# Two conditioned low-rank expert layers with top-two routing over 1024 tokens

A Trainium2 kernel in raw Bass, and a series of changes to it. Each change is traced through the code, then its result is given.

The kernel gives each engine one hand-ordered program and joins the programs with semaphores. PE transposes tokens and weights into PSUM banks in the order listed in `FILLS`; ACT copies out the high part and counts it in `hi_ready`, DVE subtracts to get the low part and counts it in `lo_ready`, and plain copies count in `emptied`. Weight products such as `M1`, `Q` and `c1BP` are formed first, so that each layer's router logits and low-rank activations come from a few matmuls per token tile. `gate` on DVE picks the top two experts with `Exp` from ACT, handing over through `shifted_ready` and `exp_ready` in numbered order. PE then adds the routed products onto the transposed tokens in PSUM, ACT and DVE copy the eight tiles out, and SP stores them.

## The inputs

The reference program's inputs, by name, type and shape:

~~~text
x: float32 [32, 32, 512]
itok_B_3_7: int32 [32]
itok_B_0_7: int32 [32]
L0_cond_A: float32 [8, 512, 16]
L0_cond_B: float32 [8, 16, 512]
L0_ffn_W_base: float32 [512, 512]
L0_ffn_b_base: float32 [512]
L0_ffn_W_router: float32 [8, 512]
L0_ffn_A: float32 [8, 16, 512]
L0_ffn_B: float32 [8, 512, 16]
L1_cond_W: float32 [512, 512]
L1_cond_Wr: float32 [8, 512]
L1_cond_A: float32 [8, 16, 512]
L1_cond_B: float32 [8, 512, 16]
L1_ffn_A: float32 [4, 16, 512]
L1_ffn_B: float32 [4, 512, 16]
L1_ffn_Wr: float32 [4, 512]
~~~

## The kernel

This version passes the check below.

~~~python
from contextlib import ExitStack
import concourse.bass as bass
from concourse import mybir
P = 128
F32 = mybir.dt.float32
I32 = mybir.dt.int32
F32R = mybir.dt.float32r
BF16 = mybir.dt.bfloat16
ALU = mybir.AluOpType
ACT = mybir.ActivationFunctionType
AX_X = mybir.AxisListType.X
L0_SCALE = 32.0 / 16.0
L1_SCALE = 32.0 / 16.0
FFN_SCALE = 16.0 / 16.0 ** 0.5
LANG_BIAS = 5.0
TOP_K = 2.0
LEAST = 2.0 ** -126
def adaln_ffn_two_layers(nc, x, ids0, ids1, c0A, c0B, f0W, f0b, f0Wr, f0A, f0B, c1W, c1Wr, c1A, c1B, f1A, f1B, f1Wr, out):
    NB, S, D = x.shape
    N = NB * S
    TILES = N // P
    HALF = TILES // 2
    C = D // P
    E, R = c0B.shape[0], c0B.shape[1]
    ER = E * R
    E4 = f1A.shape[0]
    ER4 = E4 * R
    NPP = ER4 + E4
    N0 = ER + E
    NQ = ER + E + NPP
    TPB = 2
    GROUPS = [range(0, 4), range(4, 6), range(6, 8)]
    HALVES = [range(0, HALF), range(HALF, TILES)]
    assert ER == P and 2 * ER4 == P and D == 4 * P and TPB * NQ <= 512 and TILES == 8
    FILLS = [["c0B", "x3", "small", "x5", "a0", "f1B", "b0", "b1", "b2", "m2"],
             ["x0", "f0A", "x4", "x7", "c1A", "a1", "m0", "m1"],
             ["x1", "fW0"], ["x2", "fW1"], ["fW2", "x6"], ["fW3", "f0B"]]
    COPIED = ["f0A", "small", "f0B", "c1A", "f1B", "b0", "b1", "b2"]
    SPLITS = ["c0B", "x0", "x1", "x2", "x3", "fW0", "c0A", "fW1", "fW2", "fW3", "H0", "M1", "x4", "x5", "x6", "x7", "f0B", "a0", "H1", "f1B", "a1", "m0",
              "m1", "m2"]
    with ExitStack() as ctx:
        def sb(name, shape, dt=F32):
            return ctx.enter_context(nc.sbuf_tensor(name, shape, dt))
        def bank(name):
            return ctx.enter_context(nc.psum_tensor(name, [P, 512], F32))
        def sem(name):
            return ctx.enter_context(nc.semaphore(name))
        def pair(name, shape):
            return sb(name + "_hi", shape, F32R), sb(name + "_lo", shape, F32R)
        x_sb = sb("x_sb", [P, TILES, D])
        c0B_sb = sb("c0B_sb", [P, D])
        c0A_sb = sb("c0A_sb", [P, E, C, R])
        f0W_sb = sb("f0W_sb", [P, C, D])
        f0A_sb = sb("f0A_sb", [P, D])
        f0Wr_sb = sb("f0Wr_sb", [E, D])
        f0b_sb = sb("f0b_sb", [C, P])
        f0B_sb = sb("f0B_sb", [P, E, C, R])
        c1W_sb = sb("c1W_sb", [P, C, D])
        c1Wr_sb = sb("c1Wr_sb", [E, D])
        c1A_sb = sb("c1A_sb", [P, D])
        c1B_sb = sb("c1B_sb", [P, E, C, R])
        pp_sb = sb("pp_sb", [NPP, D])
        f1B_sb = sb("f1B_sb", [P, E4, C, R])
        ids0_i = sb("ids0_i", [P, NB], I32)
        ids1_i = sb("ids1_i", [NB, 1], I32)
        c0A_er = sb("c0A_er", [P, C, E, R])
        f0B_er = sb("f0B_er", [P, C, E, R])
        c1B_er = sb("c1B_er", [P, C, E, R])
        f1B_er = sb("f1B_er", [P, C, E4, R])
        ident = sb("ident", [P, P])
        batch_of_token = sb("batch_of_token", [P, NB, S], BF16)
        part_i = sb("part_i", [P, 1], I32)
        part_f = sb("part_f", [P, 1])
        expert_i = sb("expert_i", [P, E], I32)
        expert_f = sb("expert_f", [P, E])
        at_least = sb("at_least", [P, E, E])
        ids0_f = sb("ids0_f", [P, NB])
        ids1_f = sb("ids1_f", [NB, 1])
        below = sb("below", [P, NB])
        mask0 = sb("mask0", [P, NB])
        lang_bias = sb("lang_bias", [P, E], BF16)
        c0BT = pair("c0BT", [P, C, ER])
        c0A_split = pair("c0A", [P, C, E, R])
        f0WT = pair("f0WT", [P, C, D])
        f0T_narrow = sb("f0T_narrow", [P, C, N0])
        M1 = pair("M1", [P, D])
        M1_narrow = sb("M1_narrow", [P, N0])
        f0BT = pair("f0BT", [P, D])
        bcol = sb("bcol", [P, C])
        ppT = sb("ppT", [P, C, NPP])
        Q = sb("Q", [P, C, NQ])
        c1BP = sb("c1BP", [P, NPP])
        f1BT_hi2 = sb("f1BT_hi2", [P, D], F32R)
        f1BT_lo = sb("f1BT_lo", [ER4, D], F32R)
        BT_full = sb("BT_full", [P, D])
        xT = sb("xT", [P, C, N])
        xTs = pair("xTs", [P, C, N])
        H_full = sb("H_full", [P, N])
        H = pair("H", [P, N])
        logits = sb("logits", [P, 2, HALF, E])
        top = sb("top", [P, 2, HALF])
        shifted = sb("shifted", [P, 2, HALF, E])
        expd = sb("expd", [P, 2, HALF, E])
        ahead = sb("ahead", [P, 2, HALF, E, E])
        before = sb("before", [P, 2, HALF, E, E], BF16)
        rank = sb("rank", [P, 2, HALF, E])
        picked = sb("picked", [P, 2, HALF, E])
        total = sb("total", [P, 2, HALF])
        inv = sb("inv", [P, 2, HALF])
        gated = sb("gated", [P, TILES, ER])
        gatedT = pair("gatedT", [P, N])
        gatedT1 = sb("gatedT1", [P, N])
        mixedT = sb("mixedT", [P, N], F32R)
        out_sb = sb("out_sb", [P, TILES, D])
        wide = [bank("w0"), bank("w1")]
        cbank = [bank(f"c{i}") for i in range(TILES // TPB)]
        tbank = [bank("t0"), bank("t1"), *cbank]
        ld = {k: sem("ld_" + k) for k in ("c0B", "x01", "x23", "xh1", "c0A", "f0W", "f0A", "small", "router", "ids",
                                          "f0B", "c1W", "c1A", "c1B", "f1B", "pp")}
        filled = [sem(f"filled{k}") for k in range(len(FILLS))]
        emptied = [sem(f"emptied{k}") for k in range(len(FILLS))]
        hi_ready = sem("hi_ready")
        lo_ready = sem("lo_ready")
        consts_made = sem("consts_made")
        repacked = sem("repacked")
        pool_step = sem("pool_step")
        setup_step = sem("setup_step")
        lang_ready = sem("lang_ready")
        h0_done = sem("h0_done")
        H_ready = sem("H_ready")
        m1_wide_done = sem("m1_wide_done")
        m1_narrow_done = sem("m1_narrow_done")
        log0_done = sem("log0_done")
        narrow_ready = sem("narrow_ready")
        qp_done = sem("qp_done")
        qp_ready = sem("qp_ready")
        bp_done = sem("bp_done")
        bp_ready = sem("bp_ready")
        xT_ready = sem("xT_ready")
        shifted_ready = sem("shifted_ready")
        exp_ready = sem("exp_ready")
        gated_ready = sem("gated_ready")
        x1T_done = sem("x1T_done")
        x1T_ready = sem("x1T_ready")
        log1_done = sem("log1_done")
        mid_done = sem("mid_done")
        y_done = sem("y_done")
        y_out = sem("y_out")
        tile6_out = sem("tile6_out")
        stored = sem("stored")
        dve_step = sem("dve_step")
        x_tok = x.rearrange("b s d -> (b s) d").rearrange("(i p) d -> p i d", p=P)
        out_tok = out.rearrange("b s d -> (b s) d").rearrange("(i p) d -> p i d", p=P)
        def er_rows(w):
            return w.rearrange("e r d -> (e r) d")
        def four_rows(w):
            return w.rearrange("e (p j) r -> p e (j r)", j=C)
        def o4(ap):
            return ap.rearrange("q (p j) -> q j p", j=C)
        def fill_bank(name):
            return next(k for k, fills in enumerate(FILLS) if name in fills)
        def fill_count(name):
            return FILLS[fill_bank(name)].index(name) + 1
        def copied_count(name):
            return sum(k in COPIED for k in FILLS[fill_bank(name)][:fill_count(name)])
        def split_count(name):
            return SPLITS.index(name) + 1
        def cols(ap, n, at=0):
            return ap[:, at:at + C * n].rearrange("p (c n) -> p c n", n=n)
        def tokens(tiles):
            return slice(tiles[0] * P, (tiles[-1] + 1) * P)
        def er(w, j):
            return w[:, j, :, :].rearrange("p e r -> p (e r)")
        def x1T_bank(h, j):
            return [cbank[2 * h], cbank[2 * h + 1], wide[0], wide[1]][j]
        def y_bank(i):
            return [*wide, *cbank[0:3], *wide, cbank[0]][i]
        WR_AT, B_AT, PP_AT = C * E, 2 * C * E, 2 * C * E + C
        block = ctx.enter_context(nc.Block())
        @block.sync
        def _(sp):
            sp.dma_start(c0B_sb[:, :], er_rows(c0B)).then_inc(ld["c0B"], 16)
            sp.dma_start(x_sb[:, 0:2, :], x_tok[:, 0:2, :]).then_inc(ld["x01"], 16)
            sp.dma_start(x_sb[:, 2:4, :], x_tok[:, 2:4, :]).then_inc(ld["x23"], 16)
            sp.dma_start(f0W_sb[:, :, :], f0W.rearrange("(k p) d -> p k d", p=P)).then_inc(ld["f0W"], 16)
            sp.dma_start(c0A_sb[:, :, :, :].rearrange("p e j r -> p e (j r)"), four_rows(c0A)).then_inc(ld["c0A"], 16)
            sp.dma_start(f0A_sb[:, :], er_rows(f0A)).then_inc(ld["f0A"], 16)
            sp.dma_start(c1Wr_sb[:, :], c1Wr).then_inc(ld["small"], 16)
            sp.dma_start(f0b_sb[:, :], f0b.rearrange("(c p) -> c p", p=P)).then_inc(ld["small"], 16)
            sp.dma_start(pp_sb[0:ER4, :], er_rows(f1A)).then_inc(ld["pp"], 16)
            sp.dma_start(pp_sb[ER4:NPP, :], f1Wr).then_inc(ld["pp"], 16)
            sp.dma_start(x_sb[:, HALF:TILES, :], x_tok[:, HALF:TILES, :]).then_inc(ld["xh1"], 16)
            sp.dma_start(c1W_sb[:, :, :], c1W.rearrange("(p j) d -> p j d", j=C)).then_inc(ld["c1W"], 16)
            sp.dma_start(f0B_sb[:, :, :, :].rearrange("p e j r -> p e (j r)"), four_rows(f0B)).then_inc(ld["f0B"], 16)
            sp.dma_start(c1A_sb[:, :], er_rows(c1A)).then_inc(ld["c1A"], 16)
            sp.dma_start(c1B_sb[:, :, :, :].rearrange("p e j r -> p e (j r)"), four_rows(c1B)).then_inc(ld["c1B"], 16)
            sp.dma_start(f1B_sb[:, :, :, :].rearrange("p e j r -> p e (j r)"), four_rows(f1B)).then_inc(ld["f1B"], 16)
            for i in range(TILES):
                if i == 6:
                    sp.wait_ge(tile6_out, 1)
                else:
                    sp.wait_ge(y_out, i + 1 if i < 6 else i)
                sp.dma_start(out_tok[:, i, :], out_sb[:, i, :]).then_inc(stored, 16)
            sp.wait_ge(stored, 16 * TILES)
        @block.gpsimd
        def _(pool):
            nc.gpsimd.memset(ident[:, :], 0.0).then_inc(pool_step, 1)
            pool.wait_ge(pool_step, 1)
            nc.gpsimd.affine_select(out=ident[:, :], in_=ident[:, :], compare_op=ALU.not_equal, fill=1.0, base=0,
                                    pattern=[[-1, P]], channel_multiplier=1).then_inc(consts_made, 1)
            nc.gpsimd.iota(part_i[:, :], pattern=[[0, 1]], base=0, channel_multiplier=1).then_inc(consts_made, 1)
            nc.gpsimd.iota(expert_i[:, :], pattern=[[1, E]], base=0, channel_multiplier=0).then_inc(consts_made, 1)
            nc.gpsimd.memset(at_least[:, :, :], 0.0).then_inc(pool_step, 1)
            pool.wait_ge(pool_step, 2)
            nc.gpsimd.affine_select(out=at_least[:, :, :], in_=at_least[:, :, :], compare_op=ALU.is_gt, fill=LEAST,
                                    base=0, pattern=[[1, E], [-1, E]], channel_multiplier=0).then_inc(consts_made, 1)
            def repack(k, src, dst):
                pool.wait_ge(ld[k], 16)
                nc.gpsimd.tensor_copy(dst[:, :, :, :], src[:, :, :, :].rearrange("p e j r -> p j e r")).then_inc(repacked, 1)
            def x_full(i):
                s = slice(i * P, (i + 1) * P)
                pool.wait_ge(lo_ready, split_count(f"x{i}"))
                nc.gpsimd.tensor_tensor(xT[:, :, s], xTs[0][:, :, s].bitcast(F32), xTs[1][:, :, s].bitcast(F32),
                                        ALU.add).then_inc(xT_ready, 1)
            repack("c0A", c0A_sb, c0A_er)
            for i in range(HALF):
                x_full(i)
            nc.gpsimd.memset(batch_of_token[:, :, :], 0.0).then_inc(pool_step, 1)
            pool.wait_ge(pool_step, 3)
            nc.gpsimd.affine_select(out=batch_of_token[:, :, :], in_=batch_of_token[:, :, :], compare_op=ALU.not_equal,
                                    fill=1.0, base=0, pattern=[[-1, NB], [0, S]],
                                    channel_multiplier=1).then_inc(consts_made, 1)
            repack("f0B", f0B_sb, f0B_er)
            repack("c1B", c1B_sb, c1B_er)
            repack("f1B", f1B_sb, f1B_er)
            for i in range(HALF, TILES):
                x_full(i)
        @block.scalar
        def _(act):
            act.dma_start(ids0_i[:, :], ids0.rearrange("(a b) -> a b", a=1).to_broadcast([P, NB])).then_inc(ld["ids"], 16)
            act.dma_start(ids1_i[:, :], ids1.rearrange("(b a) -> b a", a=1)).then_inc(ld["ids"], 16)
            act.dma_start(f0Wr_sb[:, :], f0Wr).then_inc(ld["router"], 16)
            exps_done = [0]
            def exps(e, tiles, slot=0):
                exps_done[0] += 1
                act.wait_ge(shifted_ready, exps_done[0])
                n = len(tiles)
                nc.scalar.activation(expd[:, slot, 0:n, 0:e], shifted[:, slot, 0:n, 0:e],
                                     ACT.Exp).then_inc(exp_ready, 1)
            def take(name):
                act.wait_ge(filled[fill_bank(name)], fill_count(name))
                return tbank[fill_bank(name)]
            def free(name, ins):
                ins.then_inc(emptied[fill_bank(name)], 1)
            def x_tile(i):
                t = take(f"x{i}")
                nc.scalar.copy(xTs[0][:, :, i * P:(i + 1) * P], cols(t, P)).then_inc(hi_ready, 1)
            def f0W_chunk(j):
                t = take(f"fW{j}")
                nc.scalar.copy(f0WT[0][:, j, :], t[:, :]).then_inc(hi_ready, 1)
            def H_half(h):
                s = tokens(HALVES[h])
                act.wait_ge(H_ready, h + 1)
                nc.scalar.copy(H[0][:, s], H_full[:, s]).then_inc(hi_ready, 1)
            def gated_T(name, tiles):
                t = take(name)
                nc.scalar.copy(gatedT[0][:, tokens(tiles)], t[:, 0:len(tiles) * P]).then_inc(hi_ready, 1)
            def mixed_T(name, tiles):
                t = take(name)
                nc.scalar.copy(mixedT[0:ER4, tokens(tiles)], t[0:ER4, 0:len(tiles) * P]).then_inc(hi_ready, 1)
            def gated_T1(name, tiles):
                t = take(name)
                free(name, nc.scalar.copy(gatedT1[:, tokens(tiles)], t[:, 0:len(tiles) * P]))
            def emit(i):
                act.wait_ge(y_done, i + 1)
                nc.scalar.copy(out_sb[:, i, :], y_bank(i)[:, :]).then_inc(y_out, 1)
            t = take("c0B")
            nc.scalar.copy(c0BT[0][:, :, :], cols(t, ER)).then_inc(hi_ready, 1)
            for i in range(HALF):
                x_tile(i)
            f0W_chunk(0)
            act.wait_ge(ld["c0A"], 16)
            nc.scalar.copy(c0A_split[0][:, :, :, :], c0A_sb[:, :, :, :].rearrange("p e j r -> p j e r")).then_inc(hi_ready, 1)
            for j in range(1, C):
                f0W_chunk(j)
            H_half(0)
            t = take("f0A")
            free("f0A", nc.scalar.copy(f0T_narrow[:, :, 0:ER], cols(t, ER)))
            t = take("small")
            nc.scalar.copy(f0T_narrow[:, :, ER:N0], cols(t, E))
            nc.scalar.copy(bcol[:, :], t[:, B_AT:PP_AT])
            nc.scalar.copy(ppT[:, :, :], cols(t, NPP, PP_AT))
            free("small", nc.scalar.copy(Q[:, :, ER:ER + E], cols(t, E, WR_AT)))
            act.wait_ge(m1_wide_done, 1)
            nc.scalar.copy(M1[0][:, :], wide[1][:, :]).then_inc(hi_ready, 1)
            act.wait_ge(m1_narrow_done, 1)
            nc.scalar.copy(M1_narrow[:, :], cbank[3][:, 0:N0]).then_inc(narrow_ready, 1)
            x_tile(4)
            x_tile(5)
            exps(E, HALVES[0])
            x_tile(6)
            x_tile(7)
            t = take("f0B")
            free("f0B", nc.scalar.activation(o4(BT_full[:, :]), cols(t, P), ACT.Copy, scale=L0_SCALE))
            act.wait_ge(emptied[fill_bank("f0B")], copied_count("f0B"))
            nc.scalar.copy(f0BT[0][:, :], BT_full[:, :]).then_inc(hi_ready, 1)
            act.wait_ge(qp_done, 1)
            nc.scalar.copy(Q[:, :, ER + E:NQ], cols(wide[1], NPP)).then_inc(qp_ready, 1)
            gated_T("a0", HALVES[0])
            H_half(1)
            t = take("c1A")
            free("c1A", nc.scalar.copy(Q[:, :, 0:ER], cols(t, ER)))
            act.wait_ge(bp_done, 1)
            nc.scalar.activation(c1BP[:, :], wide[0][:, 0:NPP], ACT.Copy, scale=L1_SCALE).then_inc(bp_ready, 1)
            act.wait_ge(lo_ready, split_count("f0B"))
            t = take("f1B")
            free("f1B", nc.scalar.activation(o4(BT_full[0:ER4, :]), cols(t[0:ER4, :], P), ACT.Copy, scale=FFN_SCALE))
            act.wait_ge(emptied[fill_bank("f1B")], copied_count("f1B"))
            nc.scalar.copy(f1BT_hi2[ER4:P, :], BT_full[0:ER4, :])
            nc.scalar.copy(f1BT_hi2[0:ER4, :], BT_full[0:ER4, :]).then_inc(hi_ready, 1)
            exps(E, HALVES[1])
            gated_T("a1", HALVES[1])
            exps(E, GROUPS[0])
            gated_T1("b0", GROUPS[0])
            exps(E4, GROUPS[0])
            exps(E, GROUPS[1])
            mixed_T("m0", GROUPS[0])
            gated_T1("b1", GROUPS[1])
            exps(E, GROUPS[2])
            emit(0)
            gated_T1("b2", GROUPS[2])
            exps(E4, GROUPS[1], 1)
            emit(1)
            emit(2)
            emit(3)
            exps(E4, GROUPS[2])
            mixed_T("m1", GROUPS[1])
            mixed_T("m2", GROUPS[2])
            emit(4)
            emit(5)
            emit(7)
        @block.vector
        def _(dve):
            steps = [0]
            gates_done = [0]
            def count(ins):
                steps[0] += 1
                ins.then_inc(dve_step, 1)
                return steps[0]
            def take(name):
                dve.wait_ge(filled[fill_bank(name)], fill_count(name))
                return tbank[fill_bank(name)]
            def free(name, ins):
                ins.then_inc(emptied[fill_bank(name)], 1)
            def low(name, lo, full, hi):
                dve.wait_ge(hi_ready, split_count(name))
                return nc.vector.tensor_tensor(lo, full, hi.bitcast(F32), ALU.subtract).then_inc(lo_ready, 1)
            def low_T(name, lo, hi, n, rows=P):
                t = tbank[fill_bank(name)]
                low(name, lo, cols(t[0:rows, :], n) if len(lo.shape) == 3 else t[0:rows, 0:n], hi)
            def x_tile(i):
                s = slice(i * P, (i + 1) * P)
                low_T(f"x{i}", xTs[1][:, :, s], xTs[0][:, :, s], P)
            def x_tiles(*tiles):
                for i in tiles:
                    yield
                    yield
                    x_tile(i)
            def f0W_low(j):
                low_T(f"fW{j}", f0WT[1][:, j, :], f0WT[0][:, j, :], D)
            def H_half(h):
                s = tokens(HALVES[h])
                nb = NB // 2
                dve.wait_ge(h0_done, h + 1)
                m = mask0[:, h * nb:(h + 1) * nb].unsqueeze(2).to_broadcast([P, nb, S])
                nc.vector.tensor_tensor(H_full[:, s].rearrange("p (b s) -> p b s", s=S),
                                        wide[0][:, :].rearrange("p (b s) -> p b s", s=S), m, ALU.mult).then_inc(H_ready, 1)
            def H_low(h):
                s = tokens(HALVES[h])
                low(f"H{h}", H[1][:, s], H_full[:, s], H[0][:, s])
            def interleave(*jobs):
                jobs = list(jobs)
                while jobs:
                    jobs = [job for job in jobs if next(job, "over") != "over"]
            def run(job, n):
                for _ in range(n):
                    next(job)
            def gate(slot, tiles, e, w, log_at, h_at):
                n = len(tiles)
                lg = logits[:, slot, 0:n, 0:e]
                ah = ahead[:, slot, 0:n, 0:e, 0:e]
                bf = before[:, slot, 0:n, 0:e, 0:e]
                sh = shifted[:, slot, 0:n, 0:e]
                ex = expd[:, slot, 0:n, 0:e]
                pk = picked[:, slot, 0:n, 0:e]
                tot = total[:, slot, 0:n]
                banks = [(k, cbank[tiles[k] // TPB][:, 0:TPB * w].rearrange("p (t n) -> p t n", n=w))
                         for k in range(0, n, TPB)]
                for k, b in banks:
                    at = count(nc.vector.tensor_copy(lg[:, k:k + TPB, :], b[:, :, log_at:log_at + e]))
                yield
                dve.wait_ge(dve_step, at)
                topped = count(nc.vector.tensor_reduce(top[:, slot, 0:n], lg, axis=AX_X, op=ALU.max))
                at = count(nc.vector.tensor_tensor(ah, lg.unsqueeze(2).to_broadcast([P, n, e, e]),
                                                   lg.unsqueeze(3).to_broadcast([P, n, e, e]), ALU.subtract))
                dve.wait_ge(dve_step, topped)
                nc.vector.tensor_tensor(sh, lg, top[:, slot, 0:n].unsqueeze(2).to_broadcast([P, n, e]),
                                        ALU.subtract).then_inc(shifted_ready, 1)
                yield
                dve.wait_ge(dve_step, at)
                at = count(nc.vector.tensor_tensor(bf, ah, at_least[:, 0:e, 0:e].unsqueeze(1).to_broadcast([P, n, e, e]),
                                                   ALU.is_ge))
                yield
                dve.wait_ge(dve_step, at)
                at = count(nc.vector.tensor_reduce(rank[:, slot, 0:n, 0:e], bf, axis=AX_X, op=ALU.add))
                yield
                gates_done[0] += 1
                dve.wait_ge(exp_ready, gates_done[0])
                dve.wait_ge(dve_step, at)
                at = count(nc.vector.scalar_tensor_tensor(out=pk, in0=rank[:, slot, 0:n, 0:e], scalar=TOP_K, in1=ex,
                                                          op0=ALU.is_lt, op1=ALU.mult))
                yield
                dve.wait_ge(dve_step, at)
                at = count(nc.vector.reduce_sum(tot, pk, axis=AX_X))
                yield
                dve.wait_ge(dve_step, at)
                at = count(nc.vector.reciprocal(inv[:, slot, 0:n], tot))
                yield
                dve.wait_ge(dve_step, at)
                for k in range(n):
                    b = banks[k // TPB][1]
                    last = nc.vector.scalar_tensor_tensor(
                        out=gated[:, tiles[k], 0:e * R].rearrange("p (e r) -> p e r", r=R),
                        in0=pk[:, k, :].unsqueeze(2).to_broadcast([P, e, R]), scalar=inv[:, slot, k:k + 1],
                        in1=b[:, k % TPB, h_at:h_at + e * R].rearrange("p (e r) -> p e r", r=R),
                        op0=ALU.mult, op1=ALU.mult)
                last.then_inc(gated_ready, 1)
            def x1T_half(h):
                s = tokens(HALVES[h])
                dve.wait_ge(xT_ready, HALF * (h + 1))
                for j in range(C):
                    dve.wait_ge(x1T_done, h * C + j + 1)
                    nc.vector.scalar_tensor_tensor(out=xT[:, j, s], in0=x1T_bank(h, j)[:, :], scalar=bcol[:, j:j + 1],
                                                   in1=xT[:, j, s], op0=ALU.add, op1=ALU.add).then_inc(x1T_ready, 1)
                    yield
            def gated_low(name, tiles):
                s = tokens(tiles)
                low_T(name, gatedT[1][:, s], gatedT[0][:, s], len(tiles) * P)
            def mixed_low(name, tiles):
                s = tokens(tiles)
                low_T(name, mixedT[ER4:P, s], mixedT[0:ER4, s], len(tiles) * P, ER4)
            def gate0(h):
                dve.wait_ge(log0_done, h + 1)
                yield from gate(0, HALVES[h], E, N0, ER, 0)
            def gate1(g):
                dve.wait_ge(log1_done, g + 1)
                yield from gate(0, GROUPS[g], E, NQ, ER, 0)
            def gate2(g, slot=0):
                dve.wait_ge(mid_done, g + 1)
                yield from gate(slot, GROUPS[g], E4, NQ, ER + E + ER4, ER + E)
            nc.vector.memset(lang_bias[:, :], 0.0).then_inc(setup_step, 1)
            dve.wait_ge(consts_made, 3)
            nc.vector.tensor_copy(part_f[:, :], part_i[:, :]).then_inc(setup_step, 1)
            nc.vector.tensor_copy(expert_f[:, :], expert_i[:, :]).then_inc(setup_step, 1)
            low_T("c0B", c0BT[1][:, :, :], c0BT[0][:, :, :], ER)
            for i in range(HALF):
                x_tile(i)
            dve.wait_ge(ld["ids"], 32)
            nc.vector.tensor_copy(ids0_f[:, :], ids0_i[:, :]).then_inc(setup_step, 1)
            nc.vector.tensor_copy(ids1_f[:, :], ids1_i[:, :]).then_inc(setup_step, 1)
            dve.wait_ge(setup_step, 5)
            nc.vector.tensor_scalar(mask0[:, :], ids0_f[:, :], -float(R), part_f[:, 0:1], ALU.mult,
                                    ALU.add).then_inc(setup_step, 1)
            nc.vector.tensor_scalar(lang_bias[0:NB, :], expert_f[0:NB, :], ids1_f[:, 0:1], LANG_BIAS, ALU.is_equal,
                                    ALU.mult).then_inc(lang_ready, 1)
            dve.wait_ge(setup_step, 6)
            nc.vector.tensor_single_scalar(below[:, :], mask0[:, :], float(R) - 0.5, op=ALU.is_lt).then_inc(setup_step, 1)
            dve.wait_ge(setup_step, 7)
            nc.vector.scalar_tensor_tensor(out=mask0[:, :], in0=mask0[:, :], scalar=-0.5, in1=below[:, :], op0=ALU.is_gt,
                                           op1=ALU.mult).then_inc(setup_step, 1)
            dve.wait_ge(setup_step, 8)
            H_half(0)
            f0W_low(0)
            low("c0A", c0A_split[1][:, :, :, :], c0A_sb[:, :, :, :].rearrange("p e j r -> p j e r"), c0A_split[0][:, :, :, :])
            for j in range(1, C):
                f0W_low(j)
            H_low(0)
            low("M1", M1[1][:, :], wide[1][:, :], M1[0][:, :])
            x_tile(4)
            x_tile(5)
            dve.wait_ge(consts_made, 4)
            interleave(gate0(0), x_tiles(6, 7))
            low("f0B", f0BT[1][:, :], BT_full[:, :], f0BT[0][:, :])
            H_half(1)
            gated_low("a0", HALVES[0])
            H_low(1)
            interleave(x1T_half(0), gate0(1))
            low("f1B", f1BT_lo[:, :], BT_full[0:ER4, :], f1BT_hi2[0:ER4, :])
            gated_low("a1", HALVES[1])
            interleave(gate1(0))
            interleave(x1T_half(1))
            interleave(gate2(0))
            interleave(gate1(1))
            last1, mid2, last2 = gate1(2), gate2(1, 1), gate2(2)
            mixed_low("m0", GROUPS[0])
            interleave(last1)
            run(mid2, 7)
            interleave(mid2, last2)
            mixed_low("m1", GROUPS[1])
            mixed_low("m2", GROUPS[2])
            dve.wait_ge(y_done, 7)
            nc.vector.tensor_copy(out_sb[:, 6, :], y_bank(6)[:, :]).then_inc(tile6_out, 1)
        @block.tensor
        def _(pe):
            def fill(name):
                k, n = fill_bank(name), fill_count(name)
                if n > 1:
                    before = FILLS[k][n - 2]
                    if before in COPIED:
                        pe.wait_ge(emptied[k], copied_count(before))
                    else:
                        pe.wait_ge(lo_ready, split_count(before))
                return tbank[fill_bank(name)]
            def done(name, ins):
                ins.then_inc(filled[fill_bank(name)], 1)
            def transposes(dst, n, src):
                for c in range(n):
                    s = src(c)
                    k, m = s.shape
                    last = nc.tensor.transpose(dst[0:m, c * k:(c + 1) * k], s, ident[0:k, 0:k])
                return last
            def split_products(dst, a, b, start, stop, a_lo=None, b_hi=None, b_lo=None):
                n = len(a)
                for c in range(n):
                    if b_hi:
                        pe.wait_ge(hi_ready, split_count(b_hi[c]))
                    nc.tensor.matmul(dst, a[c][0], b[c][0], start=start and c == 0, stop=False, skip_group_check=True)
                if a_lo:
                    pe.wait_ge(lo_ready, split_count(a_lo))
                for c in range(n):
                    nc.tensor.matmul(dst, a[c][1], b[c][0], start=False, stop=False, skip_group_check=True)
                for c in range(n):
                    if b_lo:
                        pe.wait_ge(lo_ready, split_count(b_lo[c]))
                    last = nc.tensor.matmul(dst, a[c][0], b[c][1], start=False, stop=stop and c == n - 1,
                                            skip_group_check=True)
                return last
            def part(p, *idx):
                return p[0][idx], p[1][idx]
            def x_tile(i):
                n = f"x{i}"
                done(n, transposes(fill(n), C, lambda c: x_sb[:, i, c * P:(c + 1) * P]))
            def f0W_T(j):
                n = f"fW{j}"
                done(n, transposes(fill(n), C, lambda k: o4(f0W_sb[:, k, :])[:, j, :]))
            def h0(h, tiles):
                at = (tiles[0] - HALVES[h][0]) * P
                newest = [f"x{tiles[-1]}"] * C
                last = split_products(wide[0][:, at:at + len(tiles) * P], [part(c0BT, slice(None), c) for c in range(C)],
                                      [part(xTs, slice(None), c, tokens(tiles)) for c in range(C)], True, True,
                                      "c0B", newest, newest)
                if tiles[-1] == HALVES[h][-1]:
                    last.then_inc(h0_done, 1)
            def warm(n):
                for _ in range(n):
                    nc.tensor.transpose(wide[1][:, 0:P], ident[:, :], ident[:, :])
            def log0(h):
                pe.wait_ge(H_ready, h + 1)
                for i in HALVES[h]:
                    o = (i % TPB) * N0
                    last = nc.tensor.matmul(cbank[i // TPB][:, o:o + N0], H_full[:, i * P:(i + 1) * P], M1_narrow[:, :],
                                            start=True, stop=True, skip_group_check=True)
                last.then_inc(log0_done, 1)
            def gated_T(name, n, tiles, rows=ER):
                pe.wait_ge(gated_ready, n)
                done(name, transposes(fill(name), len(tiles), lambda k: gated[:, tiles[k], 0:rows]))
            def x1T(h, chunks):
                s = tokens(HALVES[h])
                pe.wait_ge(lo_ready, split_count(f"H{h}"))
                for j in chunks:
                    b = x1T_bank(h, j)[:, :]
                    w = slice(j * P, (j + 1) * P)
                    split_products(b, [part(M1, slice(None), w)], [part(H, slice(None), s)], True, False)
                    split_products(b, [part(f0BT, slice(None), w)], [part(gatedT, slice(None), s)], False, True,
                                   None, [f"a{h}"], [f"a{h}"]).then_inc(x1T_done, 1)
            def log1_part(tiles, chunks):
                for c in chunks:
                    pe.wait_ge(x1T_ready, tiles[0] // HALF * C + max(c + 1, 2 if len(tiles) > TPB or tiles[0] % HALF else 1))
                    for i in tiles:
                        o = (i % TPB) * NQ
                        nc.tensor.matmul(cbank[i // TPB][:, o:o + NQ], xT[:, c, i * P:(i + 1) * P], Q[:, c, :],
                                         start=(c == 0 and i % TPB == 0), stop=False, skip_group_check=True)
            def log1_bias(tiles):
                for i in tiles:
                    o = (i % TPB) * NQ + ER
                    last = nc.tensor.matmul(cbank[i // TPB][:, o:o + E],
                                            batch_of_token[:, i * (P // S):(i + 1) * (P // S), :].rearrange("p b s -> p (b s)"),
                                            lang_bias[:, :], start=False, stop=True, skip_group_check=True)
                last.then_inc(log1_done, 1)
            def mid(g):
                pe.wait_ge(emptied[fill_bank(f"b{g}")], copied_count(f"b{g}"))
                for i in GROUPS[g]:
                    o = (i % TPB) * NQ + ER + E
                    last = nc.tensor.matmul(cbank[i // TPB][:, o:o + NPP], gatedT1[:, i * P:(i + 1) * P], c1BP[:, :],
                                            start=False, stop=True, skip_group_check=True)
                last.then_inc(mid_done, 1)
            def y_back(tiles):
                for i in tiles:
                    if i > 4:
                        pe.wait_ge(y_out, i - 4)
                    for c in range(C):
                        nc.tensor.matmul(y_bank(i)[:, c * P:(c + 1) * P], xT[:, c, i * P:(i + 1) * P], ident[:, :],
                                         is_transpose=True, start=(c == 0), stop=False, skip_group_check=True)
            def y(g, tiles):
                pe.wait_ge(lo_ready, split_count(f"m{g}"))
                for i in tiles:
                    b = y_bank(i)
                    s = slice(i * P, (i + 1) * P)
                    nc.tensor.matmul(b[:, :], mixedT[:, s], f1BT_hi2[:, :], start=False, stop=False, skip_group_check=True)
                    nc.tensor.matmul(b[:, :], mixedT[0:ER4, s], f1BT_lo[:, :], start=False, stop=True,
                                     skip_group_check=True).then_inc(y_done, 1)
            pe.wait_ge(consts_made, 1)
            warm(8)
            pe.wait_ge(ld["c0B"], 16)
            done("c0B", transposes(fill("c0B"), C, lambda c: c0B_sb[:, c * P:(c + 1) * P]))
            for i in range(HALF):
                if i % 2 == 0:
                    if i == 0:
                        warm(3)
                    pe.wait_ge(ld[f"x{i}{i + 1}"], 16)
                x_tile(i)
            h0(0, range(0, TPB))
            h0(0, range(TPB, HALF))
            pe.wait_ge(ld["f0W"], 16)
            for j in range(C):
                f0W_T(j)
            pe.wait_ge(ld["f0A"], 16)
            done("f0A", transposes(fill("f0A"), C, lambda j: o4(f0A_sb[:, :])[:, j, :]))
            pe.wait_ge(ld["router"], 16)
            pe.wait_ge(ld["small"], 32)
            pe.wait_ge(ld["pp"], 32)
            b = fill("small")
            transposes(b, C, lambda j: o4(f0Wr_sb[:, :])[:, j, :])
            transposes(b[:, WR_AT:B_AT], C, lambda c: c1Wr_sb[:, c * P:(c + 1) * P])
            nc.tensor.transpose(b[:, B_AT:PP_AT], f0b_sb[:, :], ident[0:C, 0:C])
            done("small", transposes(b[:, PP_AT:PP_AT + C * NPP], C, lambda j: o4(pp_sb[:, :])[:, j, :]))
            chunks = [f"fW{j}" for j in range(C)]
            pe.wait_ge(hi_ready, split_count("c0A"))
            last = split_products(wide[1][:, :], [(er(c0A_split[0], j), er(c0A_split[1], j)) for j in range(C)],
                                  [part(f0WT, slice(None), j) for j in range(C)], True, True, "c0A", chunks, chunks)
            last.then_inc(m1_wide_done, 1)
            pe.wait_ge(repacked, 1)
            for n in ("f0A", "small"):
                pe.wait_ge(emptied[fill_bank(n)], copied_count(n))
            for j in range(C):
                last = nc.tensor.matmul(cbank[3][:, 0:N0], er(c0A_er, j), f0T_narrow[:, j, :], start=(j == 0), stop=(j == C - 1))
            last.then_inc(m1_narrow_done, 1)
            pe.wait_ge(ld["xh1"], 16)
            x_tile(4)
            x_tile(5)
            pe.wait_ge(narrow_ready, 1)
            log0(0)
            x_tile(6)
            x_tile(7)
            pe.wait_ge(ld["c1W"], 16)
            pe.wait_ge(lo_ready, split_count("M1"))
            for c in range(C):
                for j in range(C):
                    last = nc.tensor.matmul(wide[1][:, c * NPP:(c + 1) * NPP], c1W_sb[:, j, c * P:(c + 1) * P], ppT[:, j, :],
                                            start=(j == 0), stop=(j == C - 1), skip_group_check=True)
            last.then_inc(qp_done, 1)
            pe.wait_ge(repacked, 2)
            done("f0B", transposes(fill("f0B"), C, lambda j: er(f0B_er, j)))
            h0(1, HALVES[1])
            gated_T("a0", 1, HALVES[0])
            pe.wait_ge(ld["c1A"], 16)
            done("c1A", transposes(fill("c1A"), C, lambda c: c1A_sb[:, c * P:(c + 1) * P]))
            pe.wait_ge(H_ready, 2)
            pe.wait_ge(repacked, 3)
            for j in range(C):
                last = nc.tensor.matmul(wide[0][:, 0:NPP], er(c1B_er, j), ppT[:, j, :], start=(j == 0), stop=(j == C - 1))
            last.then_inc(bp_done, 1)
            log0(1)
            x1T(0, [0, 1])
            pe.wait_ge(repacked, 4)
            done("f1B", transposes(fill("f1B"), C, lambda j: er(f1B_er, j)))
            pe.wait_ge(qp_ready, 1)
            pe.wait_ge(bp_ready, 1)
            x1T(0, [2, 3])
            log1_part(GROUPS[0], [0, 1, 2])
            gated_T("a1", 2, HALVES[1])
            log1_part(GROUPS[0], [3])
            pe.wait_ge(consts_made, 5)
            pe.wait_ge(lang_ready, 1)
            log1_bias(GROUPS[0])
            x1T(1, [0, 1, 2])
            gated_T("b0", 3, GROUPS[0])
            x1T(1, [3])
            mid(0)
            log1_part(GROUPS[1], range(C))
            log1_bias(GROUPS[1])
            gated_T("m0", 4, GROUPS[0], ER4)
            log1_part(GROUPS[2], range(C))
            log1_bias(GROUPS[2])
            gated_T("b1", 5, GROUPS[1])
            y_back([0])
            mid(1)
            y_back([1, 2, 3])
            y(0, [0])
            y(0, [1])
            gated_T("b2", 6, GROUPS[2])
            y(0, [2])
            mid(2)
            y(0, [3])
            gated_T("m1", 7, GROUPS[1], ER4)
            y_back([4, 5, 6, 7])
            gated_T("m2", 8, GROUPS[2], ER4)
            y(1, GROUPS[1])
            y(2, GROUPS[2])
_INS = ['x', 'itok_B_3_7', 'itok_B_0_7', 'L0_cond_A', 'L0_cond_B', 'L0_ffn_W_base', 'L0_ffn_b_base', 'L0_ffn_W_router',
        'L0_ffn_A', 'L0_ffn_B', 'L1_cond_W', 'L1_cond_Wr', 'L1_cond_A', 'L1_cond_B', 'L1_ffn_A', 'L1_ffn_B', 'L1_ffn_Wr']
_OUTS = [((32, 32, 512), 'float32')]
def kernel(**inputs):
    import numpy as _np
    import concourse.bacc as _bacc
    from concourse import mybir as _mybir
    from concourse.bass_utils import run_bass_kernel_spmd as _run
    nc = _bacc.Bacc("TRN2", target_bir_lowering=False, num_devices=1)
    arrays, args = {}, []
    for name in _INS:
        a = _np.ascontiguousarray(inputs[name])
        arrays[f"in_{name}_dram"] = a
        args.append(nc.dram_tensor(f"in_{name}_dram", a.shape, _mybir.dt.from_np(a.dtype), kind="ExternalInput").ap())
    for i, (shape, dtype) in enumerate(_OUTS):
        dt = _mybir.dt.from_np(_np.dtype(dtype))
        args.append(nc.dram_tensor(f"out_{i}_dram", shape, dt, kind="ExternalOutput").ap())
    adaln_ffn_two_layers(nc, *args)
    r = _run(nc, [arrays], core_ids=[0])
    got = tuple(r.results[0][f"out_{i}_dram"] for i in range(len(_OUTS)))
    return got[0]
~~~

## The check

Each version is built for the chip and then run in the instruction-level simulator with its race detector on. The run must end, and the outputs must be finite and agree with the reference within bounds. A version can fail by a data race (a PSUM bank conflict among them), a semaphore race, a deadlock, NaN or inf, wrong values, a read of memory that it has not written, or a refusal by the build. The simulator fills memory that was never written with NaN and refuses most reads of bytes that still belong to an earlier tile.

## Change 1, to the kernel above

~~~diff
--- before.py
+++ after.py
@@ -310,31 +310,29 @@
             H_half(1)
             t = take("c1A")
             free("c1A", nc.scalar.copy(Q[:, :, 0:ER], cols(t, ER)))
-            act.wait_ge(bp_done, 1)
-            nc.scalar.activation(c1BP[:, :], wide[0][:, 0:NPP], ACT.Copy, scale=L1_SCALE).then_inc(bp_ready, 1)
             act.wait_ge(lo_ready, split_count("f0B"))
             t = take("f1B")
             free("f1B", nc.scalar.activation(o4(BT_full[0:ER4, :]), cols(t[0:ER4, :], P), ACT.Copy, scale=FFN_SCALE))
             act.wait_ge(emptied[fill_bank("f1B")], copied_count("f1B"))
             nc.scalar.copy(f1BT_hi2[ER4:P, :], BT_full[0:ER4, :])
             nc.scalar.copy(f1BT_hi2[0:ER4, :], BT_full[0:ER4, :]).then_inc(hi_ready, 1)
+            act.wait_ge(bp_done, 1)
+            nc.scalar.activation(c1BP[:, :], wide[0][:, 0:NPP], ACT.Copy, scale=L1_SCALE).then_inc(bp_ready, 1)
             exps(E, HALVES[1])
             gated_T("a1", HALVES[1])
             exps(E, GROUPS[0])
             gated_T1("b0", GROUPS[0])
             exps(E4, GROUPS[0])
             exps(E, GROUPS[1])
-            mixed_T("m0", GROUPS[0])
             gated_T1("b1", GROUPS[1])
             exps(E, GROUPS[2])
-            emit(0)
+            mixed_T("m0", GROUPS[0])
+            exps(E4, GROUPS[1])
             gated_T1("b2", GROUPS[2])
-            exps(E4, GROUPS[1], 1)
-            emit(1)
-            emit(2)
-            emit(3)
+            mixed_T("m1", GROUPS[1])
             exps(E4, GROUPS[2])
-            mixed_T("m1", GROUPS[1])
+            for i in range(4):
+                emit(i)
             mixed_T("m2", GROUPS[2])
             emit(4)
             emit(5)
~~~

The change reorders ACT's program, moving the c1BP copy after f1B's copies, `mixed_T("m0")` after `exps(E, GROUPS[2])` and the first four emits later, and it drops the slot argument from `exps(E4, GROUPS[1])`. Two things are to be checked: whether `exps(E4, GROUPS[1])` uses the slot of `shifted` and `expd` that `gate2(1, 1)` uses, and whether ACT reaches `mixed_T("m0")` without needing DVE work that follows `mixed_low("m0")`.

`exps(E4, GROUPS[1])` now takes the default `slot=0`, as all eight `exps` calls do, so ACT reads `shifted` and writes `expd` at index 0. `gate2(1, 1)` puts its differences in `shifted` at index 1 and reads `expd` at index 1, which is left unwritten. That is a fault of its own, but it belongs to the seventh `exps`, and ACT stops before it.

ACT's sixth, `exps(E, GROUPS[2])`, waits for `shifted_ready` 6. Only after it comes `mixed_T("m0", GROUPS[0])`, whose copy is increment 22 of `hi_ready`.

On DVE, `gate0(0)`, `gate0(1)`, `gate1(0)`, `gate2(0)` and `gate1(1)` bring `shifted_ready` to 5. The line `last1, mid2, last2 = gate1(2), gate2(1, 1), gate2(2)` only makes generators. Next, `mixed_low("m0", GROUPS[0])` waits for `hi_ready` 22, and `interleave(last1)`, which gives the sixth `shifted_ready`, stands behind it. ACT holds at 5 of 6 and DVE at 21 of 22, each waiting for the other.

Verdict: it deadlocks.

Result: the version deadlocked.

~~~text
DeadlockException: Deadlock detected!
simulate(): machine quiescent with 32 timeline(s) still parked — deadlock:
  core 0 I-1000: parked on SemWait { wait: SyncWait { sync_type: semaphore, id: 96, ant_name: Some("barrier_Pool_Activation_PE_DVE_SP_gather"), wait_mode: sem_ge_imm, wait_value: Some(4), wait_reg: None }, receive_overhead_ns: 8 }
  core 0 I-211: parked on SemWait { wait: SyncWait { sync_type: semaphore, id: 146, ant_name: Some("shifted_ready"), wait_mode: sem_ge_imm, wait_value: Some(6), wait_reg: None }, receive_overhead_ns: 8 }
  core 0 I-213: parked on DeviceAcquire { device: Engine { engine: Activation, component: WAIT_STAGE }, role: OTHER, parts: DeviceParts { mask: 65535, mode: 0 } }
[cut]
~~~

## Change 2, to the kernel above

~~~diff
--- before.py
+++ after.py
@@ -479,33 +479,37 @@
             nc.vector.scalar_tensor_tensor(out=mask0[:, :], in0=mask0[:, :], scalar=-0.5, in1=below[:, :], op0=ALU.is_gt,
                                            op1=ALU.mult).then_inc(setup_step, 1)
             dve.wait_ge(setup_step, 8)
+            low("c0A", c0A_split[1][:, :, :, :], c0A_sb[:, :, :, :].rearrange("p e j r -> p j e r"), c0A_split[0][:, :, :, :])
             H_half(0)
-            f0W_low(0)
-            low("c0A", c0A_split[1][:, :, :, :], c0A_sb[:, :, :, :].rearrange("p e j r -> p j e r"), c0A_split[0][:, :, :, :])
-            for j in range(1, C):
-                f0W_low(j)
+            for j in range(C):
+                low_T(f"fW{j}", f0WT[1][:, j, :], f0WT[0][:, j, :], D)
             H_low(0)
+            t = take("f0A")
+            free("f0A", nc.vector.tensor_copy(f0T_narrow[:, :, 0:ER], cols(t, ER)))
             low("M1", M1[1][:, :], wide[1][:, :], M1[0][:, :])
             x_tile(4)
             x_tile(5)
             dve.wait_ge(consts_made, 4)
-            interleave(gate0(0), x_tiles(6, 7))
+            interleave(gate0(0))
+            x_tile(6)
+            x_tile(7)
             low("f0B", f0BT[1][:, :], BT_full[:, :], f0BT[0][:, :])
+            gated_low("a0", HALVES[0])
             H_half(1)
-            gated_low("a0", HALVES[0])
             H_low(1)
+            low("f1B", f1BT_lo[:, :], BT_full[0:ER4, :], f1BT_hi2[0:ER4, :])
             interleave(x1T_half(0), gate0(1))
-            low("f1B", f1BT_lo[:, :], BT_full[0:ER4, :], f1BT_hi2[0:ER4, :])
             gated_low("a1", HALVES[1])
             interleave(gate1(0))
             interleave(x1T_half(1))
             interleave(gate2(0))
             interleave(gate1(1))
-            last1, mid2, last2 = gate1(2), gate2(1, 1), gate2(2)
+            second = gate1(2)
+            for _ in range(3):
+                next(second)
+            interleave(second, gate2(1))
             mixed_low("m0", GROUPS[0])
-            interleave(last1)
-            run(mid2, 7)
-            interleave(mid2, last2)
+            interleave(gate2(2))
             mixed_low("m1", GROUPS[1])
             mixed_low("m2", GROUPS[2])
             dve.wait_ge(y_done, 7)
@@ -712,8 +716,9 @@
             y(0, [2])
             mid(2)
             y(0, [3])
+            y_back([4, 5])
             gated_T("m1", 7, GROUPS[1], ER4)
-            y_back([4, 5, 6, 7])
+            y_back([6, 7])
             gated_T("m2", 8, GROUPS[2], ER4)
             y(1, GROUPS[1])
             y(2, GROUPS[2])
~~~

The change reorders DVE's low parts and gates, adds a DVE copy of f0A into `f0T_narrow`, interleaves `gate1(2)` with `gate2(1)`, and splits PE's last `y_back`. Two things are to be checked: whether `f0T_narrow` and `emptied` stay ordered with f0A copied on both ACT and DVE, and whether `emit(0)` gets its `y_done` without needing DVE work that follows `gate2(1)`.

ACT still runs `free("f0A", nc.scalar.copy(f0T_narrow[:, :, 0:ER], cols(t, ER)))` directly after `H_half(0)`, whose copy is `hi_ready` 11. DVE's new copy follows `H_low(0)`, which waits for `hi_ready` 11, and its own `take("f0A")` waits only for `filled[1]` 2, a count from PE. DVE is thus ordered behind ACT's H0 copy but not behind the next ACT instruction, the f0A copy. Both read bank `t1` on all 128 partitions and both write the same columns of `f0T_narrow`. The Trainium skill's PSUM page counts two engines reading one bank and quadrant together as a collision. `emptied[1]` also gains 2 for f0A, so `fill("x4")`, waiting for 1, can pass with one copy still reading.

A second fault lies at `emit(0)`. It needs `y(0, [0])`, which waits for `lo_ready` 22 from `mixed_low("m0", GROUPS[0])`. DVE reaches that after `gate2(1)`, which needs `exp_ready` 7 from an `exps` behind `emit(0)`: a circle. The f0A copies come long before it, so the race is met first.

Verdict: it fails with a data race.

Result: the version failed with a data race.

~~~text
PsumBankConflict: PSUM bank conflict (core 0): DVE READ(t1) and the earlier Activation READ(t1) both use PSUM bank 7, partitions 0-31, and nothing orders them: the earlier instruction is Activation instruction #15 and engine DVE is only synchronized with Activation instructions through #14. Two engines may not access one 2048-byte PSUM bank within the same 32-partition quadrant at the same time, reads included and whether or not their bytes overlap (here partitions 0-127 on Activation and 0-127 on DVE): the bank is one single-ported RAM per partition and the hardware does not arbitrate. On trn2 the NEFF runs to completion and NRT reports TRAINIUM_NC_ERROR_TYPE_PSUM_COLLISION (NRT_EXEC_COMPLETED_WITH_ERR, code 1004), a colliding read can return corrupted data and a colliding Activation or DVE write is mostly dropped; measured for every pairing of a PE write, an Activation read or write and a DVE read or write in one block, clean across quadrants and across banks. Order the two with a semaphore wait, or put them on different banks. (neuron-cc's scheduler fences such pairs, in a pass concourse does not run; Tile serializes the accesses to each PSUM bank.)
[cut]
~~~

## Change 3, to the kernel above

~~~diff
--- before.py
+++ after.py
@@ -712,8 +712,9 @@
             y(0, [2])
             mid(2)
             y(0, [3])
+            y_back([4, 5])
             gated_T("m1", 7, GROUPS[1], ER4)
-            y_back([4, 5, 6, 7])
+            y_back([6, 7])
             gated_T("m2", 8, GROUPS[2], ER4)
             y(1, GROUPS[1])
             y(2, GROUPS[2])
~~~

The change splits PE's last `y_back` call, so that tiles 4 and 5 are transposed back before `gated_T("m1", ...)` and tiles 6 and 7 after it. Two things are to be checked: whether `y_back` of tile 5 writes `wide[0]` only after `emit(0)` has read it, and whether `y_back` of tile 4 writes `cbank[2]` only after `gate2(1, 1)` has finished reading it.

`y_bank(5)` and `y_bank(0)` are both `wide[0]`. For tile 5 `y_back` runs `pe.wait_ge(y_out, i - 4)`, a wait for 1, and the first `y_out` comes from the copy in `emit(0)`. That place holds.

`y_bank(4)` is `cbank[2]`, and `if i > 4:` gives tile 4 no wait. Tiles 4 and 5 keep their logits and activations in `cbank[2]`, which `gate2(1, 1)` reads in its first `tensor_copy` into `lg` and again in its closing `scalar_tensor_tensor` loop. DVE runs `interleave(last1)`, whose end is `gated_ready` 6, and only then `run(mid2, 7)`, which starts with that copy. Before `y_back([4, 5])` PE has waited for `gated_ready` 6 in `gated_T("b2", 6, GROUPS[2])` and for `lo_ready` 22 in `y(0, [3])`, both from DVE work in front of `run(mid2, 7)`. `gated_ready` 7, the end of `gate2(1, 1)`, is awaited in `gated_T("m1", 7, GROUPS[1], ER4)`, now after the write.

PE's transposes into all 512 columns of `cbank[2]` are therefore unordered against DVE's reads, a collision by the Trainium skill's PSUM page, and they can overwrite activations still needed.

Verdict: it fails with a data race.

Result: the version failed with a data race.

~~~text
PsumBankConflict: PSUM bank conflict (core 0): PE WRITE(c2) and the earlier DVE READ(c2) both use PSUM bank 4, partitions 0-31, and nothing orders them: the earlier instruction is DVE instruction #120 and engine PE is only synchronized with DVE instructions through #119. Two engines may not access one 2048-byte PSUM bank within the same 32-partition quadrant at the same time, reads included and whether or not their bytes overlap (here partitions 0-127 on DVE and 0-127 on PE): the bank is one single-ported RAM per partition and the hardware does not arbitrate. On trn2 the NEFF runs to completion and NRT reports TRAINIUM_NC_ERROR_TYPE_PSUM_COLLISION (NRT_EXEC_COMPLETED_WITH_ERR, code 1004), a colliding read can return corrupted data and a colliding Activation or DVE write is mostly dropped; measured for every pairing of a PE write, an Activation read or write and a DVE read or write in one block, clean across quadrants and across banks. Order the two with a semaphore wait, or put them on different banks. (neuron-cc's scheduler fences such pairs, in a pass concourse does not run; Tile serializes the accesses to each PSUM bank.)
[cut]
~~~
